# A change to a kernel

A Trainium2 kernel in raw Bass. Each change is traced through the code before it is run; then its result is given, and at the end why.

## The inputs

The reference program's inputs, by name, type and shape:

~~~text
x: float32 [32, 96, 32, 32]
L0_conv_ln1_w: float32 [96]
L0_conv_ln1_b: float32 [96]
L0_conv_ln2_w: float32 [96]
L0_conv_ln2_b: float32 [96]
L0_conv_in_proj_w: float32 [384, 96]
L0_conv_conv_f_w: float32 [192, 1, 4]
L0_conv_conv_f_b: float32 [192]
L0_conv_xproj_f_w: float32 [38, 192]
L0_conv_dtproj_f_w: float32 [192, 6]
L0_conv_dtproj_f_b: float32 [192]
L0_conv_A_f_log: float32 [192, 16]
L0_conv_D_f: float32 [192]
L0_conv_conv_b_w: float32 [192, 1, 4]
L0_conv_conv_b_b: float32 [192]
L0_conv_xproj_b_w: float32 [38, 192]
L0_conv_dtproj_b_w: float32 [192, 6]
L0_conv_dtproj_b_b: float32 [192]
L0_conv_A_b_log: float32 [192, 16]
L0_conv_D_b: float32 [192]
L0_conv_out_proj_w: float32 [96, 192]
L0_conv_dw1_w: float32 [96, 1, 3, 3, 3]
L0_conv_dw1_b: float32 [96]
L0_conv_pw1_w: float32 [384, 96]
L0_conv_pw1_b: float32 [384]
L0_conv_dw2_w: float32 [384, 1, 3, 3, 3]
L0_conv_dw2_b: float32 [384]
L0_conv_pw2_w: float32 [96, 384]
L0_conv_pw2_b: float32 [96]
L1_conv_W_in: float32 [96, 384]
L1_conv_b_in: float32 [384]
L1_conv_w_dw: float32 [192, 1, 3, 3]
L1_conv_b_dw: float32 [192]
L1_conv_A_log: float32 [768, 16]
L1_conv_Dp: float32 [768]
L1_conv_W_x: float32 [768, 38]
L1_conv_W_delta: float32 [6, 768]
L1_conv_b_delta: float32 [768]
L1_conv_ln_g: float32 [192]
L1_conv_ln_b: float32 [192]
L1_conv_W_out: float32 [192, 96]
L2_attn_w1: float32 [192, 96]
L2_attn_bn1_gamma: float32 [192]
L2_attn_bn1_beta: float32 [192]
L2_attn_bn1_mean: float32 [192]
L2_attn_bn1_var: float32 [192]
L2_attn_r: float32 [192, 192]
L2_attn_i: float32 [192, 192]
L2_attn_rb: float32 [192]
L2_attn_ib: float32 [192]
L2_attn_w2: float32 [96, 192]
L2_attn_bn2_gamma: float32 [96]
L2_attn_bn2_beta: float32 [96]
L2_attn_bn2_mean: float32 [96]
L2_attn_bn2_var: float32 [96]
L2_ffn_W1: float32 [384, 96]
L2_ffn_b1: float32 [384]
L2_ffn_W2: float32 [96, 384]
L2_ffn_b2: float32 [96]
L3_attn_w1: float32 [192, 96]
L3_attn_bn1_gamma: float32 [192]
L3_attn_bn1_beta: float32 [192]
L3_attn_bn1_mean: float32 [192]
L3_attn_bn1_var: float32 [192]
L3_attn_r: float32 [192, 192]
L3_attn_i: float32 [192, 192]
L3_attn_rb: float32 [192]
L3_attn_ib: float32 [192]
L3_attn_w2: float32 [96, 192]
L3_attn_bn2_gamma: float32 [96]
L3_attn_bn2_beta: float32 [96]
L3_attn_bn2_mean: float32 [96]
L3_attn_bn2_var: float32 [96]
L3_ffn_W1: float32 [384, 96]
L3_ffn_b1: float32 [384]
L3_ffn_W2: float32 [96, 384]
L3_ffn_b2: float32 [96]
~~~

## The kernel

This version passes the check below. Parts that the changes do not touch are left out, as marked.

~~~python
from contextlib import ExitStack
import math
import numpy as np
import concourse.bass as bass
from concourse import mybir
F32 = mybir.dt.float32
F16 = mybir.dt.float16
BF16 = mybir.dt.bfloat16
F8 = mybir.dt.float8e5
I32 = mybir.dt.int32
ALU = mybir.AluOpType
ACT = mybir.ActivationFunctionType
AX = mybir.AxisListType
IMAGES, C, HW, SIDE = 32, 96, 1024, 32
HALF = 512
# ... lines 16 to 19 left out
N = 16
# ... lines 21 to 26 left out
def nth(k):
    return k + 1 + LEAD
# ... lines 29 to 33 left out
    def sb(self, name, shape, dt=F32):
        return self.stack.enter_context(self.nc.sbuf_tensor(f"{self.stage}_{name}", shape, dt))
# ... lines 36 to 54 left out
def turns(eng, turn, before, after, unroll=UNROLL, count=IMAGES):
# ... lines 56 to 86 left out
def l0_in_proj(nc, x, w, xmp, zs):
    with ExitStack() as stack:
# ... lines 89 to 102 left out
        with nc.Block() as block:
# ... lines 104 to 165 left out
            def _(dve):
# ... lines 167 to 169 left out
                def turn(c, s):
                    c1, s1, k1 = ahead(c, s, 1)
                    if there(k1):
# ... lines 173 to 175 left out
                        dve.scalar_tensor_tensor(out=xn[:, p, :], in0=xc[:, p, :], scalar=lnw[:, 0:1],
                                                 in1=sq[:, p, :], op0=ALU.mult, op1=ALU.mult).then_inc(scl, 1)
# ... lines 178 to 217 left out
def l0_scan_inputs(nc, back, xmp, w, us, dls, duts, bts, crows, ident):
# ... lines 219 to 225 left out
    with ExitStack() as stack:
# ... lines 227 to 237 left out
        px = r.ps("px", [XD, HW]); pd = r.ps("pd", [128, 2, HW]); pt = r.ps("pt", [128, HW])
# ... lines 239 to 253 left out
        with nc.Block() as block:
# ... lines 255 to 304 left out
            def _(dve):
# ... lines 306 to 308 left out
                def turn(k, s):
                    p = s % 2
                    def convolve(j):
# ... lines 312 to 318 left out
                        for t in range(T):
                            if j == 0:
                                ins = dve.tensor_scalar(u[:, v, t, :], tap(t, p, 0), cw[:, t, 0:1], cw[:, t, 4:5],
                                                        ALU.mult, ALU.add)
                            else:
                                dve.wait_ge(taps, nth(11 * (k + 2) + 3 * j + t - 3))
                                ins = dve.scalar_tensor_tensor(out=u[:, v, t, :], in0=tap(t, p, j), scalar=cw[:, t, j:j + 1],
                                                               in1=u[:, v, t, :], op0=ALU.mult, op1=ALU.add)
                            ins.then_inc(conv if (j, t) == (3, 2) else taps, 1)
                    def times_u(t):
                        if here(k - 1):
                            dve.wait_ge(sumd, nth(T * (k - 1) + t))
                            dve.wait_ge(dutm, nth(T * (k - 2) + t))
                            dve.tensor_tensor(du[:, t, :], dl[:, (s + 1) % 2, t, :], u[:, (s - 1) % UNROLL, t, :], ALU.mult)\
                               .then_inc(dud, 1)
                    def minus_abs(t):
                        if here(k):
                            dve.wait_ge(dtm, nth(T * k + t))
                            dve.wait_ge(expd, nth(T * (k - 1) + t))
                            dve.tensor_scalar(ab[:, t, :].bitcast(I32), pd[:, (s + t) % 2, :].bitcast(I32), SIGN, None, ALU.bitwise_or).then_inc(absd, 1)
                    def softplus(t):
                        if here(k):
# ... lines 341 to 343 left out
                            dve.scalar_tensor_tensor(out=dl[:, p, t, :], in0=pd[:, (s + t) % 2, :], scalar=0.0, in1=ln[:, t, :],
# ... lines 345 to 353 left out
            def _(pe):
                pe.wait_ge(s_w, ready)
                pe.wait_ge(const, nth(1))
                def turn(k, s):
# ... lines 358 to 377 left out
                    def deltas(k, s, t):
# ... lines 379 to 383 left out
                        for hs in HALVES:
                            if t < 2:
                                mm = pe.matmul(pd[:, (s + t) % 2, hs], wd[:, 0:DLOW], dts[:, p, t, hs], start=True, stop=True)
                            else:
                                for h in range(2):
                                    mm = pe.matmul(pd[64 * h:64 * h + 64, (s + t) % 2, hs], wd[:, DLOW:DI], dts[:, p, h, hs],
# ... lines 390 to 455 left out
def l0_out_proj(nc, x, ysf, ysb, zs, w, xm, n2):
    with ExitStack() as stack:
# ... lines 458 to 474 left out
        with nc.Block() as block:
# ... lines 476 to 509 left out
            def _(dve):
# ... lines 511 to 514 left out
                def turn(c, s):
# ... lines 516 to 522 left out
                    if there(k2):
# ... lines 524 to 527 left out
                        for q, rows in parts:
                            dve.wait_ge(ysum, nth(2 * k2 + q))
                            dve.tensor_tensor(z[rows, s2, q, :], yf[rows, s2, q, :], z[rows, s2, q, :], ALU.mult)\
# ... lines 531 to 534 left out
                    if there(k):
# ... lines 536 to 538 left out
                        dve.scalar_tensor_tensor(out=xn[:, p, :], in0=xc[:, p, :], scalar=lnw[:, 0:1],
                                                 in1=sq[:, p, :], op0=ALU.mult, op1=ALU.mult).then_inc(scl, 1)
# ... lines 541 to 589 left out
def banded_conv(nc, stage, tile_of, frame_of, weights, bias, taps_w, steps, per_step, deep, func):
# ... lines 591 to 593 left out
    PRODS, RAWS, OUTS, RING = 3, 2, 2, 6
# ... lines 595 to 627 left out
    with ExitStack() as stack:
# ... lines 629 to 636 left out
        vol = r.sb("vol", [128, RING, HW])
        acc = r.sb("acc", [128, 4, HW]); prod = r.sb("prod", [128, PRODS, HW]); sm = r.sb("sm", [128, 2, HW])
        wt = r.sb("wt", [128, steps, 10 + 18 * deep]); bt = r.sb("bt", [128, UNITS, 32])
        pc = r.ps("pc", [128, 4, 2, 2, SEQS, SIDE]); pd = r.ps("pd", [128, 2, HW])
# ... lines 641 to 644 left out
        s_vol = [r.dma_sem(f"vol{k}") for k in range(RING)]
        s_ot = [r.dma_sem(f"ot{k}") for k in range(OUTS)]
        s_sm = [r.dma_sem(f"sm{k}") for k in range(2)]
# ... lines 648 to 651 left out
        lead_tiles = [ot[:, 0, :], ot[:, 1, :], sm[:, 0, :], sm[:, 1, :]]
# ... lines 653 to 661 left out
        def frame_slot(i, f):
            return vol[:, (i * FRAMES + f) % RING, :]
        def frame_loaded(i, f):
            at = i * FRAMES + f
            return s_vol[at % RING], 16 * len(frame_of(i, f)) * (at // RING + 1)
        def kept(count):
            return 16 * count * sum(len(to) for _, _, to in frame_of(0, 0))
        with nc.Block() as block:
            @block.sync
            def _(sp):
# ... lines 672 to 678 left out
                def load_frame(i, f):
                    at = i * FRAMES + f
                    if at < steps * FRAMES:
                        if at >= RING:
                            reader = at - RING
                            sp.wait_ge(merged, nth(min(reader + 1, reader // FRAMES * FRAMES + FRAMES - 1)))
                        for rows, of, _ in frame_of(i, f):
                            sp.dma_start(frame_slot(i, f)[rows, :], of).then_inc(s_vol[at % RING], 16)
# ... lines 687 to 693 left out
                def store_frame(i, f):
                    if i >= 0:
                        sp.wait_ge(done, nth(i * FRAMES + f))
                        for rows, _, targets in frame_of(i, f):
                            for to in targets:
                                sp.dma_start(to, sm[rows, f % 2, :]).then_inc(s_sm[f % 2], 16)
# ... lines 700 to 708 left out
                for f in range(3, RING):
# ... lines 710 to 783 left out
            def _(act):
# ... lines 785 to 832 left out
                def close(i, f):
                    act.wait_ge(merged, nth(i * FRAMES + f))
                    act.activation(sm[:, f % 2, :], sm[:, f % 2, :], func, bias=wt[:, i, 9 + 18 * deep:10 + 18 * deep]).then_inc(done, 1)
# ... lines 836 to 884 left out
            def _(dve):
# ... lines 886 to 903 left out
                def merge(i, f):
# ... lines 905 to 909 left out
                    dve.tensor_tensor(sm[:, f % 2, :], pd[:, f % 2, :], acc[:, f % 4, :], ALU.add).then_inc(merged, 1)
                if not deep:
                    dve.memset(pd[:, :, :], 0.0).then_inc(cleared, 1)
# ... lines 913 to 918 left out
                for i in range(steps):
                    seen = {}
                    for n, (f, tap) in enumerate(plan):
                        ys, xs = span(tap[1]), span(tap[2])
                        target = pixels(pd[:, f % 2, :])[:, ys, xs]
                        of = pixels(frame_slot(i, f + tap[0]))
                        of = of[:, ys.start + tap[1]:ys.stop + tap[1], xs.start + tap[2]:xs.stop + tap[2]]
                        if f not in seen:
# ... lines 927 to 929 left out
                            dve.tensor_scalar(target, of, wt[:, i, column(tap)], None, ALU.mult).then_inc(tapd, 1)
                        else:
                            dve.wait_ge(tapd, nth(i * TAPS + seen[f]))
                            dve.scalar_tensor_tensor(out=target, in0=of, scalar=wt[:, i, column(tap)], in1=target,
                                                     op0=ALU.mult, op1=ALU.add).then_inc(tapd, 1)
# ... lines 935 to 1005 left out
def l1_in_proj(nc, g2, xm, w, x0, xx, zs):
    TILES = HID // 128
    OUTS = ((0, 128), (128, 128), (256, 128), (384, 64))
    with ExitStack() as stack:
# ... lines 1010 to 1021 left out
        const, back, resid, summed, mean, neg, cent, sqd, var, lnv, rstd, xnd, proj, evac, evacd, passed = r.step_sems(
            "const", "back", "resid", "summed", "mean", "neg", "cent", "sqd", "var", "lnv", "rstd", "xnd", "proj", "evac", "evacd",
# ... lines 1024 to 1028 left out
        with nc.Block() as block:
# ... lines 1030 to 1057 left out
            def _(dve):
                dve.memset(eps[:, :], 1e-5).then_inc(const, 1)
                dve.wait_ge(s_w, ready)
                def turn(k, s):
                    p, o = s % 2, (s + 1) % 2
                    if there(k + 1):
# ... lines 1064 to 1066 left out
                        dve.tensor_scalar(stats[:, o, NEG:NEG + 1], pg[:, 0:1], -1.0, None, ALU.mult).then_inc(neg, 1)
# ... lines 1068 to 1074 left out
                    if there(k + 2):
                        dve.wait_ge(back, nth(k + 2))
                        dve.wait_ge(s_x[p], (k + 2 - p) * 8)
                        dve.wait_ge(summed, nth(k))
                        dve.scalar_tensor_tensor(out=xo[:, p, :], in0=po[:, :], scalar=b2[:, 0:1], in1=xin[:, p, :],
                                                 op0=ALU.add, op1=ALU.add).then_inc(resid, 1)
                    if there(k + 1):
                        dve.wait_ge(rstd, nth(k + 1))
                        dve.wait_ge(sqd, nth(k + 1))
                        dve.tensor_scalar(xc[:, o, :], xc[:, o, :], stats[:, o, RSTD:RSTD + 1], None, ALU.mult).then_inc(xnd, 1)
                turns(dve, turn, 2, 0, 2)
            @block.tensor
            def _(pe):
                pe.wait_ge(s_w, ready)
                def turn(k, s):
# ... lines 1090 to 1116 left out
                    if there(k + 2):
                        pe.wait_ge(summed, nth(k + 2))
# ... lines 1119 to 1122 left out
            def _(act):
                act.wait_ge(s_w, ready)
                act.wait_ge(const, nth(0))
                def turn(k, s):
                    p, o = s % 2, (s + 1) % 2
                    if there(k + 1):
                        act.wait_ge(cent, nth(k + 1))
                        act.wait_ge(var, nth(k - 1))
                        act.wait_ge(summed, nth(k + 1))
# ... lines 1132 to 1137 left out
                    if there(k + 2):
# ... lines 1139 to 1141 left out
                        act.activation(sq[:, p, :], xo[:, p, :], ACT.Copy, accum_out=stats[:, p, SUM:SUM + 1]).then_inc(summed, 1)
# ... lines 1143 to 1149 left out
def l1_scan_inputs(nc, u1, w, dls, duts, bts, crows, ident):
    T, HT = 6, 3
# ... lines 1152 to 1154 left out
    with ExitStack() as stack:
# ... lines 1156 to 1161 left out
        dut = r.sb("dut", [128, 2, BLOCKS, HT * 128])
# ... lines 1163 to 1165 left out
        px = r.ps("px", [128, HW]); pd = r.ps("pd", [128, 2, HW]); pt = r.ps("pt", [128, HW])
# ... lines 1167 to 1180 left out
        def in_order(s, t):
            row = u[:, s % UNROLL, U_OF[t % HT], :]
            return row[:, ::-1] if t >= HT else row
        with nc.Block() as block:
            @block.sync
            def _(sp):
# ... lines 1187 to 1190 left out
                def turn(k, s):
                    for t in range(T):
# ... lines 1193 to 1198 left out
                        if v % HT == HT - 1 and there(m):
                            g = v // HT
# ... lines 1201 to 1236 left out
            def _(dve):
# ... lines 1238 to 1240 left out
                for g in range(2):
                    dve.tensor_tensor(wsum[:, 2 * g, :], wx[:, HT * g, :], wx[:, HT * g + 1, :], ALU.add).then_inc(wsummed, 1)
                    dve.tensor_copy(wsum[:, 2 * g + 1, :], wx[:, HT * g + 2, :]).then_inc(wsummed, 1)
                def turn(k, s):
                    for t in range(T):
                        if there(k):
# ... lines 1247 to 1250 left out
                            dve.tensor_scalar(dl[:, t, :], pd[:, t % 2, :], 0.0, None, ALU.max).then_inc(plus, 1)
                            dve.wait_ge(plus, nth(q))
                            dve.wait_ge(expd, nth(q - 3))
                            dve.scalar_tensor_tensor(out=ab[:, t % 3, :], in0=dl[:, t, :], scalar=-2.0,
                                                     in1=pd[:, t % 2, :], op0=ALU.mult, op1=ALU.add).then_inc(absd, 1)
                        m, v = back(k, t, DU)
                        if there(m):
                            dve.wait_ge(sumd, nth(T * m + v))
                            dve.wait_ge(dutm, nth(T * m + v - 2))
                            dve.tensor_tensor(du[:, v % 2, :], dl[:, v, :], in_order(s + (t - DU) // T, v), ALU.mult)\
# ... lines 1261 to 1263 left out
            def _(pe):
# ... lines 1265 to 1267 left out
                def turn(k, s):
                    p = (s + 1) % 2
                    def project():
                        pe.wait_ge(s_in[(s + 1) % UNROLL], (k + 1 - (s + 1) % UNROLL) * (16 // UNROLL) + 16)
                        pe.wait_ge(btc, nth(k))
                        for hs in HALVES:
                            for c in range(4):
                                row = u[:, (s + 1) % UNROLL, c % 2, :]
                                row = row[:, ::-1] if c >= 2 else row
                                mm = pe.matmul(px[:, hs], wsum[:, c, :], row[:, hs], start=(c == 0), stop=(c == 3))
                        mm.then_inc(xd, 1)
                    def deltas(m, v):
                        pe.wait_ge(dtc, nth(m))
                        pe.wait_ge(absd, nth(T * m + v - 2))
                        for hs in HALVES:
                            mm = pe.matmul(pd[:, v % 2, hs], wd[:, v, :], dts[:, (s + (t + 2) // T) % 2, hs],
                                           start=True, stop=True)
                        mm.then_inc(dtm, 1)
                    def turn_du(m, v):
                        q = T * m + v
                        pe.wait_ge(dud, nth(q))
                        pe.wait_ge(dutc, nth(q - 1))
                        for b in range(BLOCKS):
                            mm = pe.transpose(pt[:, b * 128:(b + 1) * 128], du[:, v % 2, b * 128:(b + 1) * 128], idt[:, :])
                        mm.then_inc(dutm, 1)
                    def turn_b():
                        pe.wait_ge(dtc, nth(k + 1))
                        for b in range(BLOCKS):
                            mm = pe.matmul(px[:, b * N:(b + 1) * N], dts[:, p, b * 128:(b + 1) * 128], idt[:, 0:N],
                                           start=True, stop=True)
                        mm.then_inc(btm, 1)
                    for t in range(T):
                        m, v = back(k, t, TURN)
                        if there(m):
                            turn_du(m, v)
                        m, v = back(k, t, -2)
                        if there(m):
                            deltas(m, v)
                        if t == 1 and there(k + 1):
                            project()
                        if t == 3 and there(k + 1):
                            turn_b()
                turns(pe, turn, 1, 1)
            @block.scalar
            def _(act):
                act.preload_act_table_set("natural_log_exp_and_others")
                act.wait_ge(s_w, ready)
                act.wait_ge(const, nth(1))
                def turn(k, s):
                    p = (s + 1) % 2
                    def read():
                        act.wait_ge(xd, nth(k + 1))
                        act.wait_ge(dtm, nth(T * (k - 1) + T - 1))
                        act.wait_ge(btm, nth(k - 1))
                        act.wait_ge(s_c[p], (k + 1 - p) * 8)
                        act.activation(dts[0:XD, p, :], px[0:XD, :], ACT.Copy).then_inc(dtc, 1)
                    for t in range(T):
                        m, v = back(k, t, OUT)
                        if there(m):
                            g = v // HT
                            act.wait_ge(dutm, nth(T * m + v))
                            act.wait_ge(s_du[g], m * 16)
                            act.activation(dut[:, g, :, (v % HT) * 128:(v % HT + 1) * 128],
                                           pt[:, :].rearrange("p (b c) -> p b c", b=BLOCKS), ACT.Copy).then_inc(dutc, 1)
                        if there(k):
                            q = T * k + t
                            act.wait_ge(absd, nth(q))
                            act.wait_ge(sumd, nth(q - 3))
                            act.activation(ln[:, t % 3, :], ab[:, t % 3, :], ACT.Exp).then_inc(expd, 1)
                            act.wait_ge(expd, nth(q))
                            act.activation(ln[:, t % 3, :], ln[:, t % 3, :], ACT.Ln, bias=1.0).then_inc(lnd, 1)
                        if t == 2 and there(k + 1):
                            read()
                        if t == 4 and there(k + 1):
                            act.wait_ge(btm, nth(k + 1))
                            act.wait_ge(s_bt[p], (k + 1 - p) * 8)
                            act.activation(bt[:, p, :], px[:, 0:BLOCKS * N], ACT.Copy).then_inc(btc, 1)
                turns(act, turn, 1, 1)
def l1_scans(nc, dls, u1, duts, bts, crows, ys, alog, skip, ident):
    T, HT = 6, 3
    BLOCKS = HW // 128
    SCALED = 5
    HALF_OF = (range(0, 3), range(3, SCALED))
# ... lines 1351 to 1356 stand in the diff
        r = Room(nc, "l1s", stack)
        dl = r.sb("dl", [128, 2, HT, HW])
        u = r.sb("u", [128, 2, HW])
        dut = r.sb("dut", [128, 2, BLOCKS, HT * 128])
# ... lines 1361 to 1367 stand in the diff
        bd = r.sb("bd", [128, N, BLOCKS - SCALED, 128])
        idt = r.sb("id", [128, 128])
        pd = r.ps("pd", [128, 2, HW]); py = r.ps("py", [128, 2, HW])
        s_w = r.dma_sem("w")
        s_in = [r.dma_sem(f"in{s}") for s in range(2)]
        s_cc = [r.dma_sem(f"cc{s}") for s in range(4)]
        s_y = [r.dma_sem(f"y{s}") for s in range(2)]
        aexp, anegd, skipd, multlo, multhi, diagd, expd, trd, scan, summed, prodb, proda, yb, ya, zeroed, heldb, helda, backb, backa, finb, fina, passed = r.step_sems(
            "aexp", "aneg", "skipd", "multlo", "multhi", "diagd", "expd", "trd", "scan", "summed", "prodb", "proda", "yb", "ya", "zeroed", "heldb", "helda", "backb", "backa", "finb", "fina", "passed")
        consts = [(a[:, :, :], alog), (dd[:, :, :], skip), (idt[:, :], ident)]
        ready = 16 * len(consts)
        def loaded(eng, b, half):
            eng.wait_ge(s_in[half], b * LOADS[half] + LOADS[half])
        def images(eng, body):
            body(0, True, False)
            with eng.Fori(1, IMAGES - 1) as b:
                body(b, False, False)
            body(IMAGES - 1, False, True)
        with nc.Block() as block:
            @block.sync
            def _(sp):
                load_all(sp, s_w, consts)
                def load(b, half):
                    sp.dma_start(dut[:, half, :, :], duts[bass.ds(b, 1), half].rearrange("a p n -> p (a n)"))\
                      .then_inc(s_in[half], 16)
                    sp.dma_start(bt[:, half, :, :], bts[bass.ds(b, 1)].rearrange("a p n -> p (a n)"))\
                      .then_inc(s_in[half], 16)
                    sp.dma_start(dl[:, half, :, :], dls[bass.ds(b, 1), HT * half:HT * half + HT].rearrange(
                        "a t p n -> p (a t) n")).then_inc(s_in[half], 16)
                    if half == 1:
                        sp.dma_start(u[:, :, :], u1[bass.ds(b, 1)].rearrange("a t p n -> p (a t) n"))\
                          .then_inc(s_in[half], 16)
                def spread_c(b, rnd):
                    sp.wait_ge(proda, nth(b * ROUNDS + rnd - 4))
                    sp.sem_inc(passed, 1)
                    sp.dma_start(cc[:, rnd % 4:rnd % 4 + 1, :],
                                 crows[bass.ds(b + rnd // ROUNDS, 1), rnd % N, :].partition_broadcast(128))\
                      .then_inc(s_cc[rnd % 4], 16)
                def store(b):
                    for j, rows, fin in ((1, slice(0, DHIGH), finb), (0, slice(0, DLOW), fina)):
                        sp.wait_ge(fin, nth(b))
                        sp.sem_inc(passed, 1)
                        sp.dma_start(one(ys[:, j, rows], b), yo[rows, j * HW:j * HW + HW]).then_inc(s_y[j], 16)
                def body(b, first, final):
                    for rnd in range(ROUNDS):
                        if not (final and rnd + 3 >= ROUNDS):
                            spread_c(b, rnd + 3)
                        if rnd == 4 and not first:
                            store(b - 1)
                        if rnd == 5 and not first:
                            load(b, 1)
                        if rnd == 20 and not final:
                            load(b + 1, 0)
                for j in range(2):
                    sp.sem_inc(s_y[j], 16)
                for half in range(2):
                    load(0, half)
                for rnd in range(3):
                    spread_c(0, rnd)
                images(sp, body)
                store(IMAGES - 1)
                for j in range(2):
                    sp.wait_ge(s_y[j], 16 * IMAGES + 16)
            @block.gpsimd
            def _(pool):
                def body(b, first, final):
                    for rnd in range(ROUNDS):
                        q, s = b * ROUNDS + rnd, b * STEPS + rnd * HT
                        way = slice(None, None, -1 if rnd >= N else 1)
# ... lines 1437 to 1448 stand in the diff
                        pool.tensor_tensor(pa[:, rnd % 2, way], sm[:, rnd % 2, :], cc[:, rnd % 4, :], ALU.mult)\
                            .then_inc(proda, 1)
                with pool.Fori(0, IMAGES) as b:
                    body(b, False, False)
            @block.tensor
            def _(pe):
                pe.wait_ge(s_w, ready)
                def turn(b, s):
                    rnd, j = s // HT, s % HT
                    half, n = rnd // N, rnd % N
                    pe.wait_ge(scan, nth(b * STEPS + s - 2))
                    pe.wait_ge(diagd, nth(b * N + (N - 1 if half else n)))
                    for blk in range(SCALED, BLOCKS):
                        pe.matmul(pd[:, s % 2, blk * 128:blk * 128 + 128], dut[:, half, blk, j * 128:j * 128 + 128],
                                  bd[:, n, blk - SCALED, :], start=True, stop=True)
                    for made, blocks in zip((multlo, multhi), HALF_OF):
                        pe.wait_ge(made, nth(b * ROUNDS + rnd))
                        for blk in blocks:
                            mm = pe.transpose(pd[:, s % 2, blk * 128:blk * 128 + 128],
                                              dm[:, rnd % 2, blk, j * 128:j * 128 + 128], idt[:, :])
                    mm.then_inc(trd, 1)
                def add_y(b, rnd, prods, made, target, done, fin):
                    pe.wait_ge(made, nth(b * ROUNDS + rnd))
                    if rnd == 0:
                        pe.wait_ge(fin, nth(b - 1))
                    for blk in range(BLOCKS):
                        mm = pe.matmul(target[:, blk * 128:blk * 128 + 128], prods[:, rnd % 2, blk * 128:blk * 128 + 128], idt[:, :],
                                       start=(rnd == 0 and blk % 4 == 0), stop=(rnd == ROUNDS - 1), is_transpose=True,
                                       skip_group_check=True)
                    mm.then_inc(done, 1)
                def add_b(b, rnd):
                    add_y(b, rnd, pb, prodb, py[:, 1, :], yb, finb)
                def add_a(b, rnd):
                    add_y(b, rnd, pa, proda, py[:, 0, :], ya, fina)
                def back_b(b):
                    pe.wait_ge(zeroed, nth(0))
                    pe.wait_ge(heldb, nth(b))
                    for blk in range(BLOCKS):
                        for fold in range(2):
                            at = blk * 128 + fold * DHIGH
                            mm = pe.matmul(py[:, 1, blk * 128:blk * 128 + 128], yo[:, HW + at:HW + at + 128], idt[:, :],
                                           start=(blk % 4 == 0 and fold == 0), stop=(fold == 1), is_transpose=True,
                                           skip_group_check=True)
                    mm.then_inc(backb, 1)
                def back_a(b):
                    pe.wait_ge(helda, nth(b))
                    for blk in range(BLOCKS):
                        mm = pe.matmul(py[:, 0, blk * 128:blk * 128 + 128], yo[:, blk * 128:blk * 128 + 128], idt[:, :],
                                       start=(blk % 4 == 0), stop=True, is_transpose=True, skip_group_check=True)
                    mm.then_inc(backa, 1)
                def body(b, first, final):
                    for s in range(STEPS):
                        rnd, j = s // HT, s % HT
                        if not (final and s + 1 == STEPS):
                            turn(b + (s + 1) // STEPS, (s + 1) % STEPS)
                        if not first:
                            if (rnd, j) == (0, 1):
                                add_b(b - 1, ROUNDS - 1)
                            if (rnd, j) == (0, 2):
                                add_a(b - 1, ROUNDS - 1)
                            if (rnd, j) == (1, 2):
                                back_b(b - 1)
                            if (rnd, j) == (2, 0):
                                back_a(b - 1)
                        if (rnd, j) == (2, 2):
                            add_b(b, 0)
                            add_b(b, 1)
                        if (rnd, j) == (3, 0):
                            add_a(b, 0)
                        if (rnd, j) == (3, 1):
                            add_a(b, 1)
                        if rnd > 2 and j == 1:
                            add_b(b, rnd - 1)
                        if rnd > 2 and j == 2:
                            add_a(b, rnd - 1)
                turn(0, 0)
                images(pe, body)
                add_b(IMAGES - 1, ROUNDS - 1)
                add_a(IMAGES - 1, ROUNDS - 1)
                back_b(IMAGES - 1)
                back_a(IMAGES - 1)
            @block.vector
            def _(dve):
                dve.memset(yo[:, 2 * HW:], 0.0).then_inc(zeroed, 1)
                dve.wait_ge(s_w, ready)
                dve.wait_ge(aexp, nth(0))
                dve.tensor_scalar(a[:, :, :], a[:, :, :], -1.0, None, ALU.mult).then_inc(anegd, 1)
                dve.tensor_tensor(dsum[:, :, :], dd[:, :, 0:1], dd[:, :, 1:2], ALU.add).then_inc(skipd, 1)
                for m in range(2, 4):
                    dve.wait_ge(skipd, nth(m - 2))
                    dve.tensor_tensor(dsum[:, :, :], dsum[:, :, :], dd[:, :, m:m + 1], ALU.add).then_inc(skipd, 1)
                dve.wait_ge(skipd, nth(2))
                def finish(b, j, rows, back, fin):
                    dve.wait_ge(back, nth(b))
                    dve.scalar_tensor_tensor(out=yo[rows, j * HW:j * HW + HW], in0=u[rows, j, :], scalar=dsum[rows, j, 0:1],
                                             in1=py[rows, j, :], op0=ALU.mult, op1=ALU.add).then_inc(fin, 1)
                def finish_b(b):
                    finish(b, 1, slice(0, DHIGH), backb, finb)
                def finish_a(b):
                    finish(b, 0, slice(0, DLOW), backa, fina)
                def body(b, first, final):
                    for s in range(STEPS):
                        rnd, j = s // HT, s % HT
# ... lines 1552 to 1566 stand in the diff
                        if rnd == 2 and j == 1 and not first:
                            finish_a(b - 1)
                images(dve, body)
                finish_b(IMAGES - 1)
                finish_a(IMAGES - 1)
            @block.scalar
            def _(act):
                act.wait_ge(s_w, ready)
                act.activation(a[:, :, :], a[:, :, :], ACT.Exp).then_inc(aexp, 1)
                act.wait_ge(anegd, nth(0))
                def decay(b, s):
                    half, n, j = s // (N * HT), s // HT % N, s % HT
                    act.wait_ge(scan, nth(b * STEPS + s - 3))
                    act.activation(da[:, j, :], dl[:, half, j, :], ACT.Exp, scale=a[:, HT * half + j, n:n + 1])\
                       .then_inc(expd, 1)
                def times_b(b, rnd, blocks):
                    half, n = rnd // N, rnd % N
                    if blocks.start == 0:
                        if n == 0:
                            loaded(act, b, half)
                        if half == 0:
                            if not (isinstance(b, int) and b == 0):
                                act.wait_ge(trd, nth((b - 1) * STEPS + (N + n) * HT + HT - 1))
                            for blk in range(SCALED, BLOCKS):
                                ins = act.activation(bd[:, n, blk - SCALED, :], idt[:, :], ACT.Identity,
                                                     scale=bt[:, half, blk, n:n + 1])
                            ins.then_inc(diagd, 1)
                        act.wait_ge(trd, nth(b * STEPS + (rnd - 1) * HT - 1))
                    for blk in blocks:
                        ins = act.activation(dm[:, rnd % 2, blk, :], dut[:, half, blk, :], ACT.Identity,
                                             scale=bt[:, half, blk, n:n + 1])
                        if blk == HALF_OF[0].stop - 1:
                            ins.then_inc(multlo, 1)
                    if blocks.stop == SCALED:
                        ins.then_inc(multhi, 1)
                def hold(b, j, done, held):
                    act.wait_ge(done, nth(b * ROUNDS + ROUNDS - 1))
                    act.wait_ge(s_y[j], b * 16 + 16)
                    act.activation(yo[:, j * HW:j * HW + HW], py[:, j, :], ACT.Identity).then_inc(held, 1)
                def body(b, first, final):
                    for rnd in range(ROUNDS):
                        ahead = not (final and rnd + 1 == ROUNDS)
                        m, v = b + (rnd + 1) // ROUNDS, (rnd + 1) % ROUNDS
                        for j, blocks in enumerate(STEP_BLOCKS[v // N]):
                            decay(b, rnd * HT + j)
                            if not first and (rnd, j) == (1, 1):
                                hold(b - 1, 1, yb, heldb)
                            if not first and (rnd, j) == (1, 2):
                                hold(b - 1, 0, ya, helda)
                            if ahead:
                                times_b(m, v, blocks)
                times_b(0, 0, range(0, SCALED))
                images(act, body)
                hold(IMAGES - 1, 1, yb, heldb)
                hold(IMAGES - 1, 0, ya, helda)
def l1_out_proj(nc, x0, ys, zs, w, x1):
    with ExitStack() as stack:
        r = Room(nc, "l1out", stack)
        y = r.sb("y", [128, UNROLL, 2, HW])
        z, yc = (r.sb(n, [128, UNROLL, 2, HW]) for n in ("z", "yc"))
        yg, sq = (r.sb(n, [128, 2, 2, HW]) for n in ("yg", "sq"))
        rs = r.sb("rs", [128, 2, HW])
        xin = r.sb("xin", [C, UNROLL, HW]); xo = r.sb("xo", [C, 2, HW])
        avg = r.sb("avg", [128, 128]); lg = r.sb("lg", [128, 2]); lb = r.sb("lb", [128, 2]); eps = r.sb("eps", [128, 1])
        wo = r.sb("wo", [128, 2, C])
        pm, pv = (r.ps(n, [128, HW]) for n in ("pm", "pv")); po = r.ps("po", [C, HW])
        s_w = r.dma_sem("w")
        s_y, s_z, s_xin = ([r.dma_sem(f"{n}{v}") for v in range(UNROLL)] for n in ("y", "z", "xin"))
        s_x = [r.dma_sem(f"x{p}") for p in range(2)]
        const, zeroed, mean, cent, sqr, var, lnv, rstd, scl, gate, proj, resid, passed = r.step_sems(
            "const", "zeroed", "mean", "cent", "sqr", "var", "lnv", "rstd", "scl", "gate", "proj", "resid", "passed")
        consts = [(avg[:, :], w["avg192"]), (lg[:, :], w["ln_g"]), (lb[:, :], w["ln_b"]), (wo[:, 0, :], w["wo"][0:DLOW, :]),
                  (wo[0:DHIGH, 1, :], w["wo"][DLOW:DI, :])]
        ready = 16 * len(consts)
        parts = ((0, slice(0, DLOW)), (1, slice(0, DHIGH)))
        with nc.Block() as block:
            @block.sync
            def _(sp):
                load_all(sp, s_w, consts)
                def load_y(k, v):
# ... lines 1647 to 1680 left out
            def _(dve):
# ... lines 1682 to 1687 left out
                def turn(k, s):
# ... lines 1689 to 1695 left out
                    if there(k):
# ... lines 1697 to 1699 left out
                        for q, rows in parts:
                            dve.scalar_tensor_tensor(out=yg[rows, p, q, :], in0=yc[rows, s % UNROLL, q, :],
                                                     scalar=lg[rows, q:q + 1], in1=rs[rows, p, :],
                                                     op0=ALU.mult, op1=ALU.mult).then_inc(scl, 1)
                        for q, rows in parts:
                            dve.wait_ge(scl, nth(2 * k + q))
                            dve.scalar_tensor_tensor(out=yg[rows, p, q, :], in0=yg[rows, p, q, :], scalar=lb[rows, q:q + 1],
                                                     in1=z[rows, s % UNROLL, q, :], op0=ALU.add, op1=ALU.mult).then_inc(gate, 1)
# ... lines 1708 to 1760 left out
def attention(nc, stage, t_in, w, t_out):
# ... lines 1762 to 1764 left out
    with ExitStack() as stack:
# ... lines 1766 to 1804 left out
        with nc.Block() as block:
# ... lines 1806 to 1949 left out
            def _(dve):
# ... lines 1951 to 1954 left out
                dve.tensor_tensor(row[:, 2, :], bn1[:, GAMMA, :], row[:, 1, :], ALU.mult).then_inc(const, 1)
                dve.wait_ge(const, nth(2))
                dve.tensor_tensor(row[:, 0, :], bn1[:, MEAN, :], row[:, 2, :], ALU.mult).then_inc(const, 1)
                dve.wait_ge(const, nth(3))
                dve.tensor_tensor(row[:, 3, :], bn1[:, BETA, :], row[:, 0, :], ALU.subtract).then_inc(const, 1)
                dve.tensor_tensor(col[:, 2:3], bn2[:, GAMMA:GAMMA + 1], col[:, 1:2], ALU.mult).then_inc(const, 1)
                dve.wait_ge(const, nth(5))
                dve.tensor_tensor(col[:, 0:1], bn2[:, MEAN:MEAN + 1], col[:, 2:3], ALU.mult).then_inc(const, 1)
# ... lines 1963 to 1965 left out
                dve.tensor_tensor(w1[:, :], w1[:, :], ph[0:C + 1, 0, 0:DI], ALU.mult).then_inc(const, 1)
                def turn(k, s):
# ... lines 1968 to 1997 left out
                    if there(k + 1):
# ... lines 1999 to 2010 left out
                        for g, scale in enumerate((ROOT, -ROOT)):
                            dve.scalar_tensor_tensor(out=tz[:, p, g], in0=pq[:, :, :], scalar=scale, in1=td[:, p, 0:4:2, :],
                                                     op0=ALU.mult, op1=ALU.add).then_inc(spin, 1)
                    if there(k + 2):
                        dve.wait_ge(rstd, nth(k + 2))
                        dve.wait_ge(hmm, nth(TT * k + TT - 1))
                        dve.tensor_tensor(xn[0:C, s % 2, :], xc[:, s % 2, :], sq[:, s % 2, :], ALU.mult).then_inc(xnd, 1)
                    if there(k - 3):
# ... lines 2019 to 2034 left out
                        for half, sign in enumerate((1.0, -1.0)):
                            for b, scale in ((0, sign), (1, sign * ROOT)):
                                dve.scalar_tensor_tensor(out=blocks(xo[:, p, HALVES[half]])[:, :, b, :],
                                                         in0=blocks(ov)[:, :, b, :], scalar=scale, in1=blocks(ev)[:, :, b, :],
                                                         op0=ALU.mult, op1=ALU.add).then_inc(whole, 1)
# ... lines 2040 to 2043 left out
def quant_ffn(nc, stage, t_in, w, t_out):
    TILES = HID // 128
    with ExitStack() as stack:
# ... lines 2047 to 2069 left out
        with nc.Block() as block:
# ... lines 2071 to 2102 left out
            def _(dve):
# ... lines 2104 to 2111 left out
                def turn(k, s):
# ... lines 2113 to 2124 left out
                    if there(k + 1):
# ... lines 2126 to 2129 left out
                        dve.tensor_tensor(x8[:, p, :], xc[:, p, :], sq[:, p, :], ALU.mult, saturate=False).then_inc(xnd, 1)
# ... lines 2131 to 2214 left out
def l0_scans(nc, stage, dls, us, duts, bts, crows, ys, alog, skip, ident):
    T = 3
    BLOCKS = HW // 128
    ROUNDS = 2 * N
    STEPS = ROUNDS * T
# ... lines 2220 to 2226 left out
    with ExitStack() as stack:
# ... lines 2228 to 2231 left out
        cc = r.sb("cc", [128, 4, T, HW])
        dm = r.sb("dm", [128, 2, BLOCKS, T * 128])
        da = r.sb("da", [128, 4, HW]); h = r.sb("h", [128, 6, HW])
# ... lines 2235 to 2238 left out
        pd = r.ps("pd", [128, 2, HALF]); py = r.ps("py", [128, T, HW])
        s_w = r.dma_sem("w")
        s_in = [r.dma_sem(f"in{s}") for s in range(2)]
        s_cc = [r.dma_sem(f"cc{s}") for s in range(4)]
# ... lines 2243 to 2259 left out
        with nc.Block() as block:
            @block.sync
            def _(sp):
# ... lines 2263 to 2268 left out
                def spread_c(c, rnd):
# ... lines 2270 to 2273 left out
                    row = cc[:, rnd % 4, :, :]
# ... lines 2275 to 2285 left out
                def body(c, first, final):
                    for rnd in range(ROUNDS):
                        if not (final and rnd + 3 >= ROUNDS):
# ... lines 2289 to 2307 left out
            def _(pool):
                pool.wait_ge(cleared, nth(0))
                def multiply(c, rnd):
# ... lines 2311 to 2315 left out
                    pool.tensor_tensor(out, src, bt[:, p, :, LAST, n:n + 1].broadcast_to([128, 2, 192]), ALU.mult)\
                        .then_inc(multlast, 1)
                def body(c, first, final):
                    for s in range(STEPS):
                        rnd, j, k = s // T, s % T, c * STEPS + s
                        pool.wait_ge(scanhi, nth(k))
                        if j == 0:
                            pool.wait_ge(s_cc[rnd % 4], c * (ROUNDS // 4 * SPREAD) + rnd // 4 * SPREAD + SPREAD)
                        pool.wait_ge(ysum, nth(k - 4))
                        pool.tensor_tensor(pr[:, s % 4, :], h[:, s % 6, :], cc[:, rnd % 4, j, :], ALU.mult).then_inc(prod, 1)
                        if j == 0 and not (final and rnd + 1 == ROUNDS):
                            multiply(c + (rnd + 1) // ROUNDS, (rnd + 1) % ROUNDS)
# ... lines 2328 to 2333 left out
            def _(pe):
                pe.wait_ge(s_w, ready)
                def turn(s, half):
                    rnd, j = s // T, s % T
                    for blk in range(4 * half, 4 * half + 4):
                        at = (blk - 4 * half) * 128
                        mm = pe.transpose(pd[:, half, at:at + 128], dm[:, rnd % 2, blk, COLUMNS[j]:COLUMNS[j] + 128], idt[:, :])
                    return mm
                def turn_lo(c, s):
                    pe.wait_ge(multlo, nth(c * ROUNDS + s // T))
                    pe.wait_ge(scanlo, nth(c * STEPS + s - 1))
                    turn(s, 0).then_inc(trlo, 1)
                def turn_hi(c, s):
                    pe.wait_ge(multhi, nth(c * ROUNDS + s // T))
                    pe.wait_ge(multlast, nth(c * ROUNDS + s // T))
# ... lines 2349 to 2360 left out
                def body(c, first, final):
                    for s in range(STEPS):
                        if not (first and s == 0):
                            turn_hi(c if s else c - 1, (s - 1) % STEPS)
                        summed = (c if s >= 4 else c - 1, (s - 4) % STEPS)
                        if not (first and s < 4):
                            add_y(*summed, 0)
                        if not (final and s + 1 == STEPS):
                            turn_lo(c + (s + 1) // STEPS, (s + 1) % STEPS)
                        if not (first and s < 4):
                            add_y(*summed, 1)
# ... lines 2372 to 2378 left out
            def _(dve):
# ... lines 2380 to 2382 left out
                dve.tensor_scalar(a[:, :, :], a[:, :, :], -1.0, None, ALU.mult).then_inc(anegd, 1)
                dve.wait_ge(cleared, nth(0))
                def scan_lo(c, s):
# ... lines 2386 to 2389 left out
                    dve.wait_ge(kept, nth(c * ROUNDS + rnd - 2))
                    dve.tensor_tensor_scan(h[:, s % 6, LO], da[:, s % 4, LO], pd[:, 0, :], st[:, rnd // N, rnd % N, j:j + 1],
                                           ALU.mult, ALU.add).then_inc(scanlo, 1)
                def scan_hi(c, s):
                    dve.wait_ge(trhi, nth(c * STEPS + s))
                    dve.wait_ge(scanlo, nth(c * STEPS + s))
                    dve.tensor_tensor_scan(h[:, s % 6, HI], da[:, s % 4, HI], pd[:, 1, :], h[:, s % 6, HALF - 1:HALF],
                                           ALU.mult, ALU.add).then_inc(scanhi, 1)
                def finish(c, p, j):
# ... lines 2399 to 2402 left out
                    dve.scalar_tensor_tensor(out=yo[:, j, :], in0=u[:, j, :], scalar=dd[:, j:j + 1], in1=py[:, j, :],
                                             op0=ALU.mult, op1=ALU.add).then_inc(fin, 1)
# ... lines 2405 to 2418 left out
            def _(act):
# ... lines 2420 to 2422 left out
                def decay(c, s):
                    rnd, j = s // T, s % T
                    act.wait_ge(scanhi, nth(c * STEPS + s - 4))
                    act.activation(da[:, s % 4, :], dl[:, rnd // N, j, :], ACT.Exp, scale=a[:, j, rnd % N:rnd % N + 1])                       .then_inc(expd, 1)
# ... lines 2427 to 2441 left out
                def body(c, first, final):
                    for s in range(STEPS):
# ... lines 2444 to 2446 left out
                        if not (final and rnd + 1 == ROUNDS):
                            multiply(c + (rnd + 1) // ROUNDS, (rnd + 1) % ROUNDS, SPLIT[j])
# ... lines 2449 to 2503 left out
    of, to = (t.rearrange("b t p n -> b (t p) n") for t in (xx, u1))
# ... lines 2505 to 2525 left out
        after = out if layer == 3 else dram("t2", (IMAGES, C, HW))
# ... lines 2527 to 2590 left out
        for to in range(4):
# ... lines 2592 to 2616 left out
        to = np.arange(max(0, 1 - x), min(32, 33 - x))
# ... lines 2618 to 2660 left out
~~~

## The check

Each version is built for the chip and then run in the instruction-level simulator with its race detector on. The run must end, and the outputs must be finite and agree with the reference within bounds. A version can fail by a data race, a semaphore race, a deadlock, NaN or inf, wrong values, a read of memory that it has not written, or a refusal by the build. The simulator fills memory that was never written with NaN and refuses most reads of bytes that still belong to an earlier tile. The race detector takes semaphore waits and drains, with what follows from them, as order. Queue order serves between TensorE's matmuls and transposes, except in the row-tile case below; on another engine it does not order a compute instruction's write after an earlier compute instruction's read, whatever the distance. It also counts as data races, when nothing orders them, two engines on one PSUM bank and 32-partition quadrant, reads included; two matmuls from different row tiles of one tiling mode into one bank and quadrant; and two Pool instructions in which different Q7 cores both read or both write the same 16 partitions, the cores being counted from each operand's start partition. A wait on an engine's compute instruction covers its earlier compute instructions. Most reads of SBUF or PSUM bytes last written under another tensor's name are refused, padding included.

## Change 1, to the kernel above

~~~diff
--- before.py
+++ after.py
@@ -1351,6 +1351,7 @@
     STEP_BLOCKS = ((range(0, 1), range(1, 3), range(3, 5)), (range(0, 2), range(2, 4), range(4, 5)))
     ROUNDS = 2 * N
     STEPS = ROUNDS * HT
+    RING = 6
     SUMS_ON_DVE = (5, 13, 21, 29)
     LOADS = (3 * 16, 4 * 16)
     with ExitStack() as stack:
@@ -1361,7 +1362,7 @@
         bt = r.sb("bt", [128, 2, BLOCKS, N])
         cc = r.sb("cc", [128, 4, HW])
         dm = r.sb("dm", [128, 2, SCALED, HT * 128])
-        da = r.sb("da", [128, 3, HW]); h = r.sb("h", [128, 4, HW])
+        da = r.sb("da", [128, 3, HW]); h = r.sb("h", [128, RING, HW])
         sm = r.sb("sm", [128, 2, HW]); pa, pb = (r.sb(n, [128, 2, HW]) for n in ("pa", "pb"))
         yo = r.sb("yo", [128, 2 * HW + DHIGH])
         a = r.sb("a", [128, T, N]); dd = r.sb("dd", [128, 2, 4]); dsum = r.sb("dsum", [128, 2, 1])
@@ -1437,12 +1438,12 @@
                         if rnd not in SUMS_ON_DVE:
                             pool.wait_ge(scan, nth(s + 1))
                             pool.wait_ge(proda, nth(q - 2))
-                            pool.tensor_tensor(sm[:, rnd % 2, :], h[:, rnd * HT % 4, :], h[:, (rnd * HT + 1) % 4, :], ALU.add)\
+                            pool.tensor_tensor(sm[:, rnd % 2, :], h[:, rnd * HT % RING, :], h[:, (rnd * HT + 1) % RING, :], ALU.add)\
                                 .then_inc(summed, 1)
                         pool.wait_ge(scan, nth(s + 2))
                         pool.wait_ge(s_cc[rnd % 4], b * (ROUNDS // 4 * 16) + rnd // 4 * 16 + 16)
                         pool.wait_ge(yb, nth(q - 2))
-                        pool.tensor_tensor(pb[:, rnd % 2, way], h[:, (rnd * HT + 2) % 4, :], cc[:, rnd % 4, :], ALU.mult)\
+                        pool.tensor_tensor(pb[:, rnd % 2, way], h[:, (rnd * HT + 2) % RING, :], cc[:, rnd % 4, :], ALU.mult)\
                             .then_inc(prodb, 1)
                         pool.wait_ge(summed, nth(q))
                         pool.wait_ge(ya, nth(q - 2))
@@ -1552,15 +1553,16 @@
                         dve.wait_ge(expd, nth(b * STEPS + s))
                         dve.wait_ge(trd, nth(b * STEPS + s))
                         if j == 0:
+                            dve.wait_ge(summed, nth(b * ROUNDS + rnd - 2))
+                        if j == 2:
                             dve.wait_ge(prodb, nth(b * ROUNDS + rnd - 2))
-                        else:
-                            dve.wait_ge(summed, nth(b * ROUNDS + rnd - 1))
-                        dve.tensor_tensor_scan(h[:, s % 4, :], da[:, j, :], pd[:, s % 2, :], 0.0, ALU.mult, ALU.add)\
+                        dve.tensor_tensor_scan(h[:, s % RING, :], da[:, j, :], pd[:, s % 2, :], 0.0, ALU.mult, ALU.add)\
                            .then_inc(scan, 1)
                         if rnd in SUMS_ON_DVE and j == 2:
                             dve.wait_ge(scan, nth(b * STEPS + s - 1))
+                            dve.wait_ge(summed, nth(b * ROUNDS + rnd - 1))
                             dve.wait_ge(proda, nth(b * ROUNDS + rnd - 2))
-                            dve.tensor_tensor(sm[:, rnd % 2, :], h[:, rnd * HT % 4, :], h[:, (rnd * HT + 1) % 4, :], ALU.add)\
+                            dve.tensor_tensor(sm[:, rnd % 2, :], h[:, rnd * HT % RING, :], h[:, (rnd * HT + 1) % RING, :], ALU.add)\
                                .then_inc(summed, 1)
                         if rnd == 2 and j == 0 and not first:
                             finish_b(b - 1)
~~~

### Trace

1. The diff, hunk by hunk.
 - Hunk 1 adds `RING = 6` in `l1_scans`.
 - Hunk 2 makes `h` `[128, RING, HW]` instead of four slots, in SBUF.
 - Hunk 3, Pool: the three reads of `h` (slots j = 0, 1 for `sm`, slot j = 2 for `pb`) are indexed modulo RING.
 - Hunk 4, DVE: at j = 0 the wait becomes `summed` of rnd - 2. At j = 1 there is no such wait. At j = 2 it is `prodb` of rnd - 2. The scan writes `h[:, s % RING, :]`. The DVE sum gains its own wait on `summed` of rnd - 1 and indexes modulo RING.

2. Space. `h` grows by 2 * 4096 = 8192 bytes per partition. With F32, and DHIGH = 64 (from the 128 + 64 split), the sizes are: dl 24576, u 8192, dut 24576, bt 1024, cc 16384, dm 15360, da 12288, h 24576, sm 8192, pa and pb 16384, yo 8448, a 384, dd 32, dsum 8, bd 24576, idt 512. The total is 185512 bytes, about 181 KiB plus small padding. The Trainium skill's SBUF page gives about 208 KiB usable. There is room.

3. Slot arithmetic. STEPS = 32 * 3 = 96, and 96 % 6 = 0, so the static `s % RING` on DVE and `rnd * HT % RING` on Pool agree across images. Even rounds use slots 0, 1, 2 and odd rounds use 3, 4, 5. Round 5: Pool reads 15 % 6 = 3, 16 % 6 = 4 and 17 % 6 = 5, and DVE wrote steps 15, 16 and 17 into the same slots. Round 31: 93 % 6 = 3, then 4 and 5. Every access of `h` in the function is in the diff, and none keeps `% 4`. The scan's initial value is 0.0, so no scan reads an older slot.

4. Is each `h` slot written before its first read, under its own name? The scan writes all 128 partitions and all HW columns of the slot. Pool waits `scan` nth(s + 1) before the sum, and nth(s + 2) before `pb`. The DVE sum waits `dve.wait_ge(scan, nth(b * STEPS + s - 1))` at j = 2, which covers j = 0 and j = 1. Slots 4 and 5 are first written at steps 4 and 5 and first read in round 1. Closed by those waits.

5. Can a scan overwrite a slot still being read? Step s replaces step s - 6, the same j of round rnd - 2.
 - j = 0 and j = 1: the reader is the sum of round rnd - 2. The wait on `summed` of rnd - 2 stands before the j = 0 scan, and the j = 1 scan follows it in DVE program order. Round 2 of image 0 waits nth(0), the sum of round 0, which read slots 0 and 1. Step 6 writes 0 and step 7 writes 1.
 - j = 2: the reader is `pb` of round rnd - 2. The wait on `prodb` of rnd - 2 stands before the scan.
 - Across images: round 0 of image b waits nth(32b - 2), the sum of round 30 of image b - 1, whose slots were 0 and 1. Correct.
 - Round 7: the sum of round 5 was made on DVE. DVE still waits on its own `summed` count, so that read has completed.
 Write after write on one slot is ordered too, because the awaited reader had itself waited on the earlier scan.

6. Does `summed`, which two engines raise, become a semaphore race? In round 5 the removed j = 1 and j = 2 waits had placed DVE's increment after Pool's round 4. The new `dve.wait_ge(summed, nth(b * ROUNDS + rnd - 1))` stands just before the DVE sum and does the same. Pool's next increment, round 6, follows its `pool.wait_ge(summed, nth(q))` of round 5. So the increments form a chain 4 (Pool), 5 (DVE), 6 (Pool). Rounds 13, 21 and 29 have the same shape, and round 0 of the next image follows Pool's own round 31. Each count is met by one increment only.

7. `sm` buffer. DVE writes `sm[:, 1]` in round 5 after `proda` of round 3, the previous reader, which had waited on its sum. Pool's round 7 sum waits `proda` of round 5, which follows `summed` of round 5. Rounds 13, 21 and 29 are odd as well. Ordered.

8. Does the looser DVE lose an order that some other buffer needed? DVE may now run about two rounds ahead of Pool.
 - `da`: the decay waits `scan` of s - 3, and the scan waits `expd` of s.
 - `pd`: PE waits `scan` of s - 2, and the scan waits `trd` of s. The two slots are separate 4 KiB halves, hence separate banks.
 - `dm` and `bd`: rewritten after `trd` counts, with no link to Pool.
 - `cc`: the DMA waits `proda` of four rounds earlier, whose Pool instruction followed `prodb` on the same `cc` slot. Is that earlier `prodb` read complete? The stated rule that a wait on an engine's compute instruction covers its earlier compute instructions closes it.
 - `dl`, `dut`, `bt`: the reload at rnd 5 comes after `spread_c(b, 8)` has waited `proda` of round 4. That implies `scan` of round 4's last step, hence `expd` and `trd` past the previous image's half 1. At rnd 20, `proda` of round 19 covers half 0 in the same way.
 - First read of `dut` half 1 by PE at s = 48: it waits `scan` of 46, hence `expd` of 46. ScalarE issues that decay after `loaded(act, b, 1)`, which stands in round 15 at j = 0, before `decay` at j = 1.
 - `u`, `py`, `yo`: the `finish` waits on `backb` and `backa` are unchanged, and the store and u reload wait `finb` and `fina`.
 None of these leaned on the removed waits.

9. Deadlock. The old j = 0 waited `prodb` of rnd - 2, and j = 1 waited `summed` of rnd - 1. The new j = 0 condition was implied earlier in the DVE stream, the `prodb` condition moves later, and the sum's `summed` condition was formerly met before the j = 1 scan. At every point DVE needs no more than before, so no new cycle can arise. Image 0 check: at (2, 0) DVE needs the sum of round 0. At (2, 2) it needs `pb` of round 0, which needs `yb` nth(-2), below the starting lead. At (4, 2) it needs `pb` of round 2, which needs `yb` of round 0. PE issues that at (2, 2) after `turn` of step 9, which needs scan 7. Round 5's DVE sum needs Pool's round 4 sum, which follows `pa` of round 3, whose `ya` of round 1 is issued by PE at (3, 1). All progress.

10. Negative counts. LEAD itself is among the left-out lines. `summed` is now awaited at nth(-2), one lower than the former nth(-1). A threshold lower than a satisfied one is also satisfied, since the wait is greater-or-equal.

11. Operands. The scan and sum keep their shapes, dtypes and start partitions; only the free offset of `h` changes. Pool still touches SBUF only, over all 128 partitions. Nothing becomes illegal.

12. Weighing. The riskiest new access is the scan at j = 1 with no wait of its own, writing a slot that Pool may have read two rounds before. It is closed by the `summed` wait of rnd - 2 at j = 0, since one sum reads both slots. The second risk, DVE's increment of `summed`, is closed by the added wait of rnd - 1. No fault was found, so the forecast is a pass.

Verdict before the run: it passes the check (chance of passing: 93 in 100).

### Result

The version passed the check. It also gave the right result on a Trainium2 chip.

## Why change 1 passed

A near version failed with a semaphore race:

~~~text
SemaphoreRace: DVE (I-56516) increments semaphore 110:l1s_summed from 37 to 38 and is not ordered after Pool (I-50413)'s wait for it >= 37, which can be met by Pool (I-50401) (incremented it to 37) and also by this update: on hardware the wait may pass after either.
~~~

From that version to this one:

~~~diff
--- before.py
+++ after.py
@@ -1561,4 +1561,5 @@
                         if rnd in SUMS_ON_DVE and j == 2:
                             dve.wait_ge(scan, nth(b * STEPS + s - 1))
+                            dve.wait_ge(summed, nth(b * ROUNDS + rnd - 1))
                             dve.wait_ge(proda, nth(b * ROUNDS + rnd - 2))
                             dve.tensor_tensor(sm[:, rnd % 2, :], h[:, rnd * HT % RING, :], h[:, (rnd * HT + 1) % RING, :], ALU.add)\
~~~

The easiest place to break is `summed`, which both Pool and DVE raise. Pool's `pa` multiply in round q waits `pool.wait_ge(summed, nth(q))`; when round q + 1 is in `SUMS_ON_DVE`, the next increment is DVE's. The old `else` wait on `summed` of rnd - 1, at j = 1 and j = 2, kept that increment behind round q's. The change removes it, and the j = 0 wait on rnd - 2 reaches only round q - 1.

The near version lacks `dve.wait_ge(summed, nth(b * ROUNDS + rnd - 1))`. DVE's sum then had `scan` and `proda` of rnd - 2 directly before it, and `summed` and `prodb` of rnd - 2 earlier in the round, beside `expd` and `trd` of each step; none of these ordered it after Pool's increment to 37 or after Pool's wait for that count. The message names the result: DVE (I-56516) could also meet Pool's wait (I-50413) for >= 37, besides Pool (I-50401). Likely 37 is round 4, 12, 20 or 28 of some image; `LEAD` is not printed.

With the line, the count is already 37 before DVE's update, so one increment meets each wait. The rule comes from the check and the message. The six slots of `h` are kept by `summed` of rnd - 2 at j = 0 and `prodb` of rnd - 2 at j = 2.

The trace in hindsight. The forecast was right. Step 6 decided it: it found that the removed waits had ordered DVE's increment of `summed`, and that the added wait restores this; the near version's message confirms it. Step 5 rightly closed slot reuse: round 2 writes slots 0 and 1 after the sum of round 0, and slot 2 after `prodb` of round 0. Step 10 rested on the unseen `LEAD`, though only on a lower threshold; step 2's DHIGH was inferred, with 185512 bytes far below the limit. The pass settles for this run the doubts over deadlock and over the rounds DVE may run ahead.

To carry over. When a ring is deepened and its waits are loosened, check whether a removed wait also ordered the increments of a semaphore that two engines raise. At each handover whose count is waited for, order the second engine's increment after the first one's previous increment, as a wait for that count does, or after the waits which that increment meets.
